# A change to a kernel

A Trainium2 kernel in Tile. Each change is traced through the code before it is run; then its result is given, and at the end why.

## The inputs

The reference program's inputs, by name, type and shape:

~~~text
x: float32 [4, 256, 256]
ctx_512: float32 [4, 64, 64]
g_xattn: float32 [4]
g_ffn: float32 [4]
L0_xattn_Wq: float32 [2048, 256]
L0_xattn_w_kc_q: float32 [16, 128, 192]
L0_xattn_w_kc_kv: float32 [16, 128, 64]
L0_xattn_W_qr: float32 [16, 192, 64]
L0_xattn_W_kr: float32 [16, 64, 64]
L0_xattn_Wo: float32 [256, 2048]
L0_ffn_gate_w: float32 [16, 256]
L0_ffn_gate_b: float32 [16]
L0_ffn_w1: float32 [16, 176, 256]
L0_ffn_b1: float32 [16, 176]
L0_ffn_w2: float32 [16, 256, 176]
L0_ffn_b2: float32 [16, 256]
L0_ffn_w3: float32 [16, 176, 256]
L0_ffn_b3: float32 [16, 176]
L0_ffn_ws1: float32 [352, 256]
L0_ffn_bs1: float32 [352]
L0_ffn_ws2: float32 [256, 352]
L0_ffn_bs2: float32 [256]
L0_ffn_ws3: float32 [352, 256]
L0_ffn_bs3: float32 [352]
L1_xattn_Wq: float32 [2048, 256]
L1_xattn_w_kc_q: float32 [16, 128, 192]
L1_xattn_w_kc_kv: float32 [16, 128, 64]
L1_xattn_W_qr: float32 [16, 192, 64]
L1_xattn_W_kr: float32 [16, 64, 64]
L1_xattn_Wo: float32 [256, 2048]
L1_ffn_w1: float32 [1024, 256]
L1_ffn_b1: float32 [1024]
L1_ffn_w2: float32 [256, 1024]
L1_ffn_b2: float32 [256]
L2_xattn_Wq: float32 [256, 256]
L2_xattn_Wkv_expand: float32 [512, 64]
L2_xattn_Wout: float32 [256, 256]
L2_ffn_weight: float32 [256, 256]
L2_ffn_bias: float32 [256]
L3_xattn_Wq: float32 [256, 256]
L3_xattn_Wkv_expand: float32 [512, 64]
L3_xattn_Wout: float32 [256, 256]
L3_ffn_gate_w: float32 [256, 8]
L3_ffn_w_gate_up: float32 [8, 256, 1024]
L3_ffn_w_down: float32 [8, 512, 256]
L3_ffn_shared_gate_up: float32 [256, 1024]
L3_ffn_shared_down: float32 [512, 256]
~~~

## The kernel

This version passes the check below. Parts that the changes do not touch are left out, as marked.

~~~python
from contextlib import ExitStack
from itertools import zip_longest
import numpy as np
import concourse.bass as bass
import concourse.tile as tile
from concourse import mybir
from concourse.masks import make_identity
from concourse._compat import with_exitstack
F32 = mybir.dt.float32
BF16 = mybir.dt.bfloat16
F16 = mybir.dt.float16
I32 = mybir.dt.int32
# ... lines 13 to 16 left out
P = 128
B, S, D = 4, 256, 256
T = B * S
NT = T // P
TH = 512
NG = T // TH
TPG = TH // P
L, DC = 64, 64
NH, DK, CQ, CQH, R = 16, 128, 192, 96, 64
NP = NH // 2
NQ = NH // 4
EPS = 1e-5
NEG = -1e30
LOWEST = -3e38
# ... lines 31 to 37 stand in the diff
def _blocks(experts, keep):
    return (T * keep + experts * (P - 1)) // P
NB0, NB3 = _blocks(E0, K0), _blocks(E3, K3)
SURE0, SURE3 = 55, 20
HOT0 = 3
W0U = 4 * F0
# ... lines 44 to 54 stand in the diff
    nc = tc.nc
    const = ctx.enter_context(tc.tile_pool(name="const", bufs=1))
    sb = ctx.enter_context(tc.tile_pool(name="sb", bufs=2))
    dram = ctx.enter_context(tc.tile_pool(name="dram", bufs=1, space=bass.MemoryType.DRAM))
    psum = ctx.enter_context(tc.tile_pool(name="psum", bufs=2, space=bass.MemoryType.PSUM))
    def ps_mm():
        return psum.tile([P, 512], F32, tag="mm", name="mm", bufs=4)
    def ps_wide():
        return psum.tile([P, 2, 512], F32, tag="wide", name="wide", bufs=2)
    def t4(shape, name, dtype=F32):
        return sb.tile(shape, dtype, tag="t4", name=name, bufs=6)
    def region(tag, cols, name):
        return sb.tile([P, cols], F32, tag=tag, name=name, bufs=1)
    class Carver:
        def __init__(self, *regions):
            self.left = list(regions)
        def __call__(self, shape, dtype=F32):
            n = int(np.prod(shape[1:]))
            words = n if dtype in (F32, I32) else (n + 1) // 2
            i = next(i for i, r in enumerate(self.left) if r.shape[1] >= words)
            cut = self.left[i][: shape[0], :words]
            self.left[i] = self.left[i][:, words:]
            if dtype != F32:
                cut = cut.bitcast(dtype)[:, :n]
            if len(shape) == 3:
                return cut.rearrange("p (a b) -> p a b", a=shape[1])
            if len(shape) == 4:
                return cut.rearrange("p (a b c) -> p a b c", a=shape[1], b=shape[2])
            return cut
    def small(shape, name, bufs=3, dtype=F32):
# ... lines 85 to 93 stand in the diff
    stream = const.tile([P, NT, D], F32, tag="x", name="x")
    x = [stream[:, t, :] for t in range(NT)]
    big = const.tile([P, BIG], F32, tag="big", name="big")
    def load_x(t, engine):
        engine.dma_start(out=x[t], in_=a["x"][t * P : (t + 1) * P, :])
    for t in range(TPG):
        load_x(t, nc.scalar if t % 2 else nc.sync)
    ident = const.tile([P, P], F32, tag="ident", name="ident")
    make_identity(nc, ident)
    ones = const.tile([P, P], F32, tag="ones", name="ones")
    nc.gpsimd.memset(ones, 1.0)
    eps = const.tile([P, 1], F32, tag="eps", name="eps")
    nc.gpsimd.memset(eps, EPS)
    def output_bias(name, src):
        c = const.tile([P, D], F32, tag="b2", name=name)
        nc.gpsimd.dma_start(out=c[: src.shape[0]], in_=src)
        return c
    fixed = const.tile([P, FIXED], F32, tag="fixed", name="fixed")
    fixed16 = const.tile([P, FIXED16], F16, tag="fixed16", name="fixed16")
    left, left16 = [fixed], [fixed16]
    def take(n, pieces=left):
        cut, pieces[0] = pieces[0][:, :n], pieces[0][:, n:]
        return cut
    ropek = take(2 * DC).rearrange("p (k d) -> p k d", k=2)
    gates = take(8)
    gate0 = take(2 * E0).rearrange("p (c e) -> p c e", c=2)
    gate0_b = take(E0)
    b1_1 = take(8)
    gate3 = take(2 * E3).rearrange("p (c e) -> p c e", c=2)
    which = take(4)
    block = take(NB0)
    full = take(8)
# ... lines 126 to 133 stand in the diff
    upto = take(E0 * E0, left16).rearrange("p (e f) -> p e f", e=E0)
    ones16 = const.tile([P, P], F16, tag="ones16", name="ones16")
# ... lines 136 to 142 stand in the diff
    def whole(src, parts=P):
        def load(w):
            nc.sync.dma_start(out=w[:parts, : src.shape[1]], in_=src)
        return load
    def halves(src, n):
# ... lines 148 to 153 left out
    def head_attention(layer, quant):
        def load(w):
            nc.sync.dma_start(out=w[:, :1024], in_=a[f"L{layer}_q_out"])
            nc.sync.dma_start(out=w[:DC, 1024:1536], in_=a[f"L{layer}_kv"])
            if quant:
                nc.sync.dma_start(
                    out=w[:, 1536:2048].rearrange("p (c d) -> p c d", c=2),
                    in_=a["L2_weight"].rearrange("(c p) d -> p c d", p=P),
# ... lines 162 to 168 stand in the diff
    loads += [(f"L1_wo{i}", whole(a["L1_wo"][i])) for i in range(2)]
    loads += [(f"L1_w{i}", whole(a[f"L1_w{i}"])) for i in (1, 2)]
    loads += [("L2", head_attention(2, True)), ("L3", head_attention(3, False))]
    loads += [("L3_sgu", halves(a["L3_shared_gate_up"], 2)), ("L3_sd", halves(a["L3_shared_down"], 4))]
    loaded: dict = {}
    at = [0, 0]
    def issue(upto=C_SLOTS):
        while at[0] < len(loads) and at[0] - at[1] < upto:
            name, load = loads[at[0]]
            w = sb.tile([P, 2048], F32, tag="C", name=f"w_{name}", bufs=C_SLOTS)
            load(w)
            loaded[name] = w
            at[0] += 1
    def used(name):
        del loaded[name]
        at[1] += 1
# ... lines 185 to 191 stand in the diff
            )
    def load_experts3(lo, hi, after=None):
        for e in range(lo, hi):
            w = big[:, e * W3 : (e + 1) * W3]
            for name, at, n in (("w_gate_up", 0, 2), ("w_down", 4 * F3, 4)):
                src = a[f"L3_{name}"][e]
                ld = nc.sync.dma_start(
                    out=w[:, at : at + n * src.shape[1]].rearrange("p (c f) -> p c f", c=n),
                    in_=src.rearrange("(c p) f -> p c f", p=P),
                )
                if after is not None:
                    tc.add_manual_dep(
# ... lines 204 to 206 left out
                        reason="not beside the sums' loads",
                    )
    w_att = big[:, :HALF]
# ... lines 210 to 215 left out
    for t in range(TPG, NT):
# ... lines 217 to 219 left out
    nc.sync.dma_start(out=w_kv0, in_=a["L0_kv"])
    issue()
    nc.sync.dma_start(out=w_o0, in_=a["L0_wo"])
    nc.sync.dma_start(out=fixed, in_=a["fixed"])
    nc.sync.dma_start(out=fixed16, in_=a["fixed16"])
# ... lines 225 to 232 stand in the diff
        rot = work[:, B * P : B * (P + DC)].rearrange("p (b d) -> p b d", b=B)
        nc.gpsimd.memset(bd_v, 0.0)
        hd = DC // 2
        cos_k = ropek[:, 0:1, :].to_broadcast([P, B, DC])
        nc.vector.tensor_tensor(kvr, ctx2, cos_k, ALU.mult)
        for lo, hi in ((0, hd), (hd, 0)):
            sin_k = ropek[:, 1:2, lo : lo + hd].to_broadcast([P, B, hd])
            nc.vector.tensor_tensor(rot[:, :, lo : lo + hd], ctx2[:, :, hi : hi + hd], sin_k, ALU.mult)
        nc.vector.tensor_tensor(kvr, kvr, rot, ALU.add)
        yield
        for j in range(2):
            rows = slice(j * L, (j + 1) * L)
            nc.vector.tensor_copy(bd_v[rows, :, j * DC : (j + 1) * DC], kvr[rows])
        yield
        ps = ps_mm()
        for b in range(B):
            nc.tensor.transpose(ps[:, b * P : (b + 1) * P], bd_v[:, b, :], ident)
        nc.scalar.copy(bd_k.rearrange("p b l -> p (b l)"), ps)
        yield
        ps = ps_mm()
        for b in range(B):
            nc.tensor.transpose(ps[:DC, b * P : (b + 1) * P], ctx2[:, b, :], ident)
        nc.scalar.copy(ctxT.rearrange("d b j l -> d (b j l)"), ps[:DC, :])
        yield
        bias_t = sb.tile([P, 512], F32, tag="low", name="bias_t", bufs=1)[:96, : 2 * F0]
# ... lines 258 to 264 stand in the diff
        yield
        nc.vector.tensor_copy(bias_0, bias_t)
        for rows in (slice(32, 64), slice(64, 96), slice(64, 96)):
            nc.vector.tensor_tensor(bias_t[rows], bias_t[rows], bias_0[rows], ALU.subtract)
            nc.vector.tensor_copy(bias_0[rows], bias_t[rows])
            yield
        zeros = t4([P, 1024], "zeros")
        nc.gpsimd.memset(zeros, 0.0)
        for half in range(2):
            zeroed(sums0[1][half * TH : (half + 1) * TH], zeros)
        for sums in (*sums0, *sums3):
            zeroed(sums[T:], zeros)
        yield
    sums0 = [dram.tile([T + P, D], F32, tag=f"sums0{i}", name=f"sums0{i}") for i in range(2)]
    sums3 = [dram.tile([T + P, D], F32, tag="sums3", name="sums3")]
    def zeroed(rows, zeros):
        nc.sync.dma_start(out=rows.rearrange("(p r) d -> p (r d)", p=P), in_=zeros[:, : rows.shape[0] * D // P])
# ... lines 282 to 287 left out
    def layernorm(g, scalar=False):
        mv = small([P, TPG, 2], "mv")
        for i in range(TPG):
            st = small([P, 6], "st")
# ... lines 292 to 296 left out
        xn = []
# ... lines 298 to 301 left out
            n = sb.tile([P, D], F32, tag="xn", name="xn", bufs=6)
# ... lines 303 to 311 left out
    def transposed(tiles, dtype=F32):
        xT = sb.tile([P, 2, TH], dtype, tag="xT", name="xT", bufs=2)
# ... lines 314 to 319 left out
    def normalised():
        out = []
        for g in range(NG):
            xn = layernorm(g)
            out.append((transposed(xn), xn))
        return out
    def mm2(ps, w, xT):
        for c in range(2):
            nc.tensor.matmul(ps, w(c), xT[:, c, :], start=(c == 0), stop=(c == 1))
# ... lines 329 to 353 left out
    def gated_add(t, ps, gate):
        nc.vector.scalar_tensor_tensor(x[t], ps, gate, x[t], ALU.mult, ALU.add)
    def in_flight(scores, attend, gate, beside=iter(())):
# ... lines 357 to 487 left out
    def latent_attend(qcT, wvo, gate, swapped=False, beside=iter(())):
# ... lines 489 to 530 left out
    def attention0(gate):
        xT = [transposed(layernorm(0))]
# ... lines 533 to 603 left out
        for n in range(6 * NQ + 2):
# ... lines 605 to 607 left out
            if f < NQ:
# ... lines 609 to 611 left out
                if m % 3 == 1 and f >= NQ - 2:
                    next(output)
            if wide is None:
# ... lines 615 to 621 left out
            if n >= 6:
                next(later, None)
        tanh = nc.scalar.activation(tg, gates, AF.Tanh)
        tc.add_manual_dep(
            tanh.ins,
            last[-1].ins.name,
            mybir.DependencyInfo(mybir.DependencyClass.NoSync, mybir.DependencyReason.SCHED_ONLY),
# ... lines 629 to 638 stand in the diff
        for h8 in range(2):
            w_kcT = loaded[f"L1_qk{h8}"][:CQH].rearrange("q (h s k) -> q h s k", h=NP, s=2)
            ps = ps_mm()
            for i in range(4):
# ... lines 643 to 652 left out
            used(f"L1_qk{h8}")
            yield
        used("L1_qr")
        w_kr = loaded["L1_kv"][:, NH * DC : NH * DC + NP * DC].rearrange("r (i d) -> r i d", i=NP)
        folded = t4([DK, NP, 2, DC], "folded")
# ... lines 658 to 664 left out
        for j, ps in enumerate(pss):
            evacuate(folded[:, :, j, :], ps.rearrange("k (i d) -> k i d", i=NP))
        folded = folded.rearrange("k i j d -> k (i j) d")
# ... lines 668 to 688 left out
    def attention1(gate):
# ... lines 690 to 692 left out
        def queries(g):
            xn = layernorm(g)
            yield
            xT = transposed(xn)
# ... lines 697 to 702 left out
        for _ in queries(0):
            pass
        latent_attend(qcT, wvo, gate, beside=zip_longest(queries(1), ternary))
        for _ in ternary:
            pass
    def keys_values(layer, kbd, vbd):
        kept[layer] = kbd, vbd = (
            kbd.rearrange("p (h b i l) -> p h b i l", h=2, b=B, i=4),
            vbd.rearrange("p (b r j d) -> p b r j d", b=B, r=NP, j=2),
        )
# ... lines 713 to 744 left out
    def attention23(layer, gate, beside):
# ... lines 746 to 750 left out
        def queries(g):
            xn = layernorm(g, layer == 3)
            yield
            xT = transposed(xn)
# ... lines 755 to 761 left out
        for _ in queries(0):
# ... lines 763 to 815 left out
            cT = sb.tile([P, 2 * P], F32, tag="xn", name="ctxTok", bufs=6)
# ... lines 817 to 823 left out
        in_flight(scores, attend, gate, zip_longest(queries(1), beside))
        if layer == 3:
            used("L3")
    def beside2(keys):
        for i in range(NT + 3):
            if i == NT + 1:
                kept["rounded"] = rounded(0)
            next(keys, None)
            yield
    def keyed(layer, gate):
        beside = iter(())
        if layer == 2:
            values = region("wqk", 2048, "values")
            for _ in keys_values(2, region("weff", 2048, "kbd2"), values[:, :1024]):
                pass
            beside = beside2(keys_values(3, region("wvo", 2048, "kbd3"), values[:, 1024:]))
# ... lines 840 to 846 stand in the diff
            for c in range(2):
                nc.tensor.matmul(
                    lg[:, t * n : (t + 1) * n], xT[g][:, c, i * P : (i + 1) * P], w[:, c, :], start=(c == 0), stop=(c == 1)
                )
        probs = cut([P, NT, n])
        softmax_inplace(probs, lg[:, : NT * n].rearrange("p (t e) -> p t e", e=n))
        yield
        m = n + 8 - keep
        ranked = cut([P, NT, m])
        nc.vector.memset(ranked[:, :, n:], LOWEST)
        if bias is None:
            nc.vector.tensor_copy(ranked[:, :, :n], probs)
        else:
            nc.vector.tensor_tensor(
                ranked[:, :, :n], probs, bias.unsqueeze(1).to_broadcast([P, NT, n]), ALU.add
            )
        top = cut([P, NT, 8])
        for t in range(NT):
            nc.vector.max(top[:, t, :], ranked[:, t, :n])
        nc.vector.memset(top[:, :, keep:], LOWEST)
        taken = cut([P, NT, m])
        for t in range(NT):
            nc.vector.match_replace(
                out=taken[:, t, :], in_to_replace=top[:, t, :], in_values=ranked[:, t, :], imm_value=TAKEN
            )
# ... lines 872 to 892 stand in the diff
            nc.gpsimd.memset(o[:, :, :8], 0.0)
        nc.vector.tensor_copy(order[0][:, :, 8:], mask)
        m16 = cut([P, NT + 1, n], F16)
        nc.vector.memset(m16[:, NT, :], 0.0)
        nc.vector.tensor_copy(m16[:, :NT, :], mask)
        ps = ps_mm()
        pos_ps = ps[:, : (NT + 1) * n].rearrange("p (t e) -> p t e", e=n)
        nc.tensor.matmul(pos_ps, before, m16, start=True, stop=False)
        for j in range(1, NT + 1):
            nc.tensor.matmul(pos_ps[:, j:, :], ones16, m16[:, : NT + 1 - j, :], start=False, stop=(j == NT))
        step, at = 1, 0
        while step < n:
            a_, b_ = order[at], order[1 - at]
            nc.vector.tensor_tensor(b_[:, :, 8:], a_[:, :, 8:], a_[:, :, 8 - step : 8 - step + n], ALU.add)
            step, at = 2 * step, 1 - at
        rank = cut([P, NT, n])
        nc.vector.tensor_tensor(rank, order[at][:, :, 8:], mask, ALU.mult)
        yield
        pos = cut([P, NT + 1, n])
# ... lines 912 to 948 left out
        ps = ps_mm()
# ... lines 950 to 978 left out
        nc.vector.tensor_tensor(
            passed,
            block[:, :nb].unsqueeze(2).to_broadcast([P, nb, n]),
            ends.unsqueeze(1).to_broadcast([P, nb, n]),
            ALU.is_ge,
        )
        nc.vector.tensor_reduce(expert, passed, AX.X, ALU.add)
        nc.vector.tensor_scalar(expert, expert, n - 1.0, None, ALU.min)
        nc.vector.tensor_scalar(offset, expert[0:1], float(stride), None, ALU.mult)
        return gather, scatter, expert, offset, used_blocks
    def stored(normal, layer, n):
        xd = dram.tile([T, D + n], F32, tag=f"xd{layer}", name=f"xd{layer}")
        for g, xn in enumerate(normal):
            for i, n in enumerate(xn):
                t = g * TPG + i
                nc.sync.dma_start(out=tiled(xd, layer)[:, t, :D], in_=n)
        return xd
    def with_weights(xd, layer, gated):
        nc.sync.dma_start(out=tiled(xd, layer)[:, :, D:], in_=gated)
    class Experts:
        def __init__(self, route, xd, n, nb, stride, width, chunk, sums, w, bias, hTs, between, rows, hot, room):
# ... lines 1000 to 1005 stand in the diff
            self.held: list = []
            self.hits: dict = {}
            self.ring = [sb.tile([P, 4, D], F32, tag="xT", name="ring", bufs=2) for _ in range(2)]
            self.weight: dict = {}
            self.xs: dict = {}
            self.at: dict = {}
            self.st: dict = {}
        def fetch(self, b):
            tag, bufs = ("xn", 6) if b < self.sure else ("low", 1)
            xs = sb.tile([P, 272 if b < self.sure else 512], F32, tag=tag, name="xs", bufs=bufs)[:, : D + self.experts]
            nc.gpsimd.indirect_dma_start(
# ... lines 1017 to 1019 left out
                in_offset=bass.IndirectOffsetOnAxis(ap=self.gather[:, b : b + 1].bitcast(U32), axis=0),
            )
            self.xs[b] = xs
        def turn(self, b):
            st = t4([P, 1024], "blk")
            ps = ps_mm()
            for c in range(2):
                nc.tensor.transpose(ps[:, c * P : (c + 1) * P], self.xs[b][:, c * P : (c + 1) * P], ident)
            copied = nc.vector.tensor_copy(st[:, :D], ps[:, :D])
            if b < self.sure and b % 8 == 0:
                n = min(8, self.sure - b)
                self.near = small([1, 8], "near", 2, I32)
                behind(nc.vector.tensor_copy(self.near[:, :n], self.offset[0:1, b : b + n]), copied)
# ... lines 1033 to 1039 stand in the diff
                self.expert[:, b : b + 1],
                self.xs.pop(b)[:, D:],
                ALU.is_equal,
                ALU.mult,
                accum_out=w,
            )
            self.st[b] = st
            self.at[b] = nc.tensor.value_load(
                offset, min_val=0, max_val=self.stride * (self.w.shape[1] // self.stride - 1)
            )
        def up(self, b):
            st, r, n = self.st[b], self.at[b], self.width
            ps = ps_wide()
            s = st[:, D : D + n]
            if self.bias is not None:
                nc.tensor.matmul(
                    ps[:, 0, : 2 * n], self.bias[1][:, b : b + 1].to_broadcast([96, P]), self.bias[0], start=True, stop=False
                )
                for c in range(2):
                    nc.tensor.matmul(
                        ps[:, 0, : 2 * n],
                        st[:, c * P : (c + 1) * P],
                        self.w[:, bass.ds(r + c * 2 * n, 2 * n)],
                        start=False,
                        stop=(c == 1),
                    )
                gate, lin = ps[:, 0, :n], ps[:, 0, n : 2 * n]
            else:
                for c in range(2):
                    for k in range(2):
                        nc.tensor.matmul(
                            ps[:, k, :n],
                            st[:, c * P : (c + 1) * P],
                            self.w[:, bass.ds(r + (2 * c + k) * n, n)],
                            start=(c == 0),
                            stop=(c == 1),
                        )
                gate, lin = ps[:, 0, :n], ps[:, 1, :n]
            nc.scalar.activation(s, gate, AF.Silu)
            self.weighted = nc.vector.scalar_tensor_tensor(s, lin, self.weight.pop(b), s, ALU.mult, ALU.mult)
# ... lines 1080 to 1098 stand in the diff
            y = self.ring[b // 4 % 2][:, b % 4, :]
            if b % 2:
                nc.vector.tensor_copy(y, ps[:, :D])
            else:
                nc.scalar.copy(y, ps[:, :D])
            if b in self.hits:
                self.held.append((self.hits.pop(b), y))
                return
            nc.gpsimd.indirect_dma_start(
                out=self.sums[b % len(self.sums)],
                out_offset=bass.IndirectOffsetOnAxis(ap=self.scatter[:, b : b + 1].bitcast(U32), axis=0),
                in_=y,
                in_offset=None,
                compute_op=ALU.add,
            )
        def hit(self, b, room, after=None):
            base, step = self.rows
            row, at = small([P, 1], "row"), small([P, NT], "at")
            copied = nc.vector.tensor_copy(row, self.scatter[:, b : b + 1])
# ... lines 1118 to 1129 left out
        def add(self, held):
            for t in range(0, NT, 2):
                ps = ps_mm()
                for u in (t, t + 1):
                    for i, (hits, y) in enumerate(held):
                        h = next(h[:, u - v, :] for h, v in hits if v <= u < v + h.shape[1])
                        at = (u - t) * D
# ... lines 1137 to 1139 left out
        def run(self, sure, collect=None):
# ... lines 1141 to 1145 left out
            used = nc.values_load(self.used, min_val=0, max_val=self.nb)
# ... lines 1147 to 1152 left out
        def blocks(self, first, last, between, ahead):
            for i in range(first, last + 2):
# ... lines 1155 to 1165 left out
                if i >= first + 2:
                    self.down(i - 2)
# ... lines 1168 to 1175 left out
    def in_three(n, first, second, third):
        for i in range(n + 2):
            for k, f in enumerate((first, second, third)):
                if 0 <= i - k < n:
                    f(i - k)
    def ffn0(gate):
        normal = normalised()
        xT = [xt for xt, _ in normal]
        xd = stored([xn for _, xn in normal], 0, E0)
        work, places = big[:, X0W : BIG - 400], Carver(big[:, BIG - 400 :])
# ... lines 1186 to 1258 stand in the diff
            groups = [slice(g * TPG, (g + 1) * TPG) for g in range(NG)]
            for g in range(NG):
                nc.sync.dma_start(out=stream[:, groups[g], :], in_=tiled(sums0[0], 0)[:, groups[g], :])
            for g in range(NG):
                nc.sync.dma_start(out=more[g], in_=tiled(sums0[1], 0)[:, groups[g], :])
            for t in range(0, NT, 2):
                two, its = slice(t, t + 2), slice(t % TPG, t % TPG + 2)
                added.append(
                    nc.vector.tensor_tensor(stream[:, two, :], stream[:, two, :], more[t // TPG][:, its, :], ALU.add)
                )
        def room(b):
            i = b - SURE0 + HOT0
            if i < 2:
                if not hits:
                    hits.append(region("wqk", 2048, "hits"))
                return [(hits[0][:, i * 1024 : (i + 1) * 1024].rearrange("p (t q) -> p t q", t=NT), 0)]
            most = sb.tile([P, 768], F32, tag="hits", name="hits", bufs=1)
            rest = sb.tile([P, 512], F32, tag="low", name="hits", bufs=1)[:, :D]
            return [(h.rearrange("p (t q) -> p t q", q=P), t) for h, t in ((most, 0), (rest, 6))]
        rows = block[:, :NT], float(NT)
        moe = Experts(
            placing, xd, E0, NB0, W0, F0, FC0, sums0, big[:, : E0 * W0], (bias_0, choice), hTs, between, rows, HOT0, room
        )
        moe.run(SURE0, collect)
        kept["fold1"] = ended[0]
        load_experts3(0, EARLY3, added[-1])
    def ffn3(gate):
        normal = normalised()
        xT = [xt for xt, _ in normal]
        xd = stored([xn for _, xn in normal], 3, E3)
# ... lines 1289 to 1295 stand in the diff
        next(steps)
# ... lines 1297 to 1329 stand in the diff
        used("L3_sd")
        keep_rows(sums3[0], 3)
        hidden = region("wvo", 2048, "hidden3")
        def hTs(st, b):
            return hidden[:, (b % 4) * 512 : (b % 4 + 1) * 512]
        moe = Experts(route[0], xd, E3, NB3, W3, F3, P, sums3, big, None, hTs, lambda i: None, None, 0, None)
        moe.run(SURE3)
    def ternary(k):
        return loaded[f"L1_w{k}"][:, :1024].bitcast(BF16)
    def three_terms(terms, v, rest, scalar):
        nc.scalar.copy(terms[0], v)
        nc.vector.tensor_tensor(rest, v, terms[0], ALU.subtract)
        (nc.scalar.copy if scalar else nc.vector.tensor_copy)(terms[1], rest)
        nc.vector.tensor_tensor(terms[2], rest, terms[1], ALU.subtract)
    def ternary1():
        n = D * 1024
        sums = small([P, 2], "sums", 1)
# ... lines 1347 to 1359 left out
        ps = ps_mm()
# ... lines 1361 to 1374 left out
    def ffn1(gate):
        b2_1 = output_bias("b2_1", a["L1_b2"].partition_broadcast(P))
        w1 = ternary(1).rearrange("p (c f) -> p c f", c=2)
        w2 = ternary(2).rearrange("p (f o) -> p f o", f=8)
        hidden = big[:, HIDDEN:].bitcast(BF16).rearrange("p (g k f t) -> p g k f t", g=NG, k=3, f=8)
        def inputs(g):
            two = sb.tile([P, 2, 2, TH], BF16, tag="xT", name="xT", bufs=2)
            more = t4([P, 1024], "more")
            third = more[:, :512].bitcast(BF16).rearrange("p (c t) -> p c t", c=2)
            xn = layernorm(g)
# ... lines 1385 to 1394 left out
        xT = [inputs(0)]
        def up(g):
            for f2 in range(4):
                if g == 0 and f2 == 1:
                    xT.append(inputs(1))
                h = t4([P, 2, TH], "h")
                for j in range(2):
                    f = 2 * f2 + j
                    ps = ps_mm()
                    for k, term in enumerate(xT[g]):
                        for c in range(2):
                            nc.tensor.matmul(
                                ps,
                                w1[:, c, f * P : (f + 1) * P],
                                term[:, c, :],
                                start=(k == 0 and c == 0),
                                stop=(k == 2 and c == 1),
                            )
                    nc.scalar.activation(h[:, j, :], ps, AF.Gelu, bias=b1_1[:, f : f + 1])
                three_terms([hidden[:, g, k, 2 * f2 : 2 * f2 + 2, :] for k in range(3)], h, h, f2 % 2 == 1)
            return hidden[:, g]
        def down(g, terms):
            for i in range(TPG):
                ps = ps_mm()
                for f in range(8):
                    for k in range(3):
                        nc.tensor.matmul(
                            ps[:, :D],
                            terms[:, k, f, i * P : (i + 1) * P],
                            w2[:, f, :],
                            start=(f == 0 and k == 0),
                            stop=(f == 7 and k == 2),
                        )
                y = sb.tile([P, D], F32, tag="xn", name="y", bufs=6)
                nc.vector.tensor_tensor(y, ps[:, :D], b2_1, ALU.add)
                gated_add(g * TPG + i, y, gate)
# ... lines 1431 to 1449 left out
        kept_2 = sb.tile([P, 768], F32, tag="hits", name="kept_2", bufs=1)
        wqT = kept_2[:, :512].rearrange("p (d o) -> p d o", d=2)
        ps = ps_mm()
# ... lines 1453 to 1462 left out
    def rounded(g):
        xn = layernorm(g, True)
# ... lines 1465 to 1488 left out
    steps = [
# ... lines 1490 to 1503 left out
    for i in range(4):
        rows = slice(i * T // 4, (i + 1) * T // 4)
        to, of = (v[rows].rearrange("(p r) d -> p (r d)", r=4) for v in (out, sums3[0]))
# ... lines 1507 to 1512 left out
    return np.repeat(np.sin(f), 2, axis=-1), np.repeat(np.cos(f), 2, axis=-1)
def _halves(w):
    return w.reshape(2, P, -1).transpose(1, 0, 2).reshape(P, -1)
def _layout(i):
# ... lines 1517 to 1528 left out
    for n in (0, 1):
        w = {k: i[f"L{n}_xattn_{k}"] for k in ("Wq", "w_kc_q", "w_kc_kv", "W_qr", "W_kr", "Wo")}
        if n == 0:
            w["W_qr"], w["w_kc_q"] = w["W_qr"][:, order], w["w_kc_q"][:, :, order]
            heads = [[h for h in range(NH) if h % 4 // 2 == up] for up in range(2)]
            rk = np.concatenate(
                [
                    np.concatenate([w[k][hs].transpose(2, 0, 1).reshape(R, -1) for k in ("W_qr", "W_kr")], axis=1)
# ... lines 1537 to 1539 left out
        kv = w["w_kc_kv"].transpose(1, 0, 2).reshape(DK, -1)
        wo = w["Wo"].T.reshape(NH, DK, D).transpose(1, 0, 2).reshape(DK, -1)
        if n == 0:
            a["L0_rk"], a["L0_kv"], a["L0_wo"] = rk, kv, wo
            wq = w["Wq"].reshape(NQ, 4, DK, D).transpose(0, 2, 1, 3).reshape(NQ, DK, -1)
            kc = w["w_kc_q"].reshape(NQ, 4, DK, CQ).transpose(0, 2, 1, 3).reshape(NQ, DK, -1)
            a["L0_qk"] = np.concatenate([wq, kc], axis=2)
        else:
            a["L1_qr"] = w["W_qr"].reshape(NH, 2, CQH, R).transpose(2, 1, 0, 3).reshape(CQH, -1)
            kr = w["W_kr"].reshape(NP, 2, DC, R).transpose(1, 3, 0, 2).reshape(2 * R, -1)
            a["L1_kv"] = np.concatenate([kv, kr], axis=1)
            a["L1_wo"] = wo.reshape(DK, 2, -1).transpose(1, 0, 2)
            qk = w["w_kc_q"].reshape(NH, DK, 2, CQH).transpose(3, 0, 2, 1).reshape(CQH, 2, -1)
# ... lines 1553 to 1569 stand in the diff
    for n in (2, 3):
        a[f"L{n}_q_out"] = np.concatenate(
            [_halves(i[f"L{n}_xattn_Wq"].T), _halves(i[f"L{n}_xattn_Wout"].T)], axis=1
        )
        a[f"L{n}_kv"] = i[f"L{n}_xattn_Wkv_expand"].T
    a["L2_weight"] = i["L2_ffn_weight"]
    a["L2_bias"] = i["L2_ffn_bias"]
    for k in ("w_gate_up", "w_down", "shared_gate_up", "shared_down"):
        a[f"L3_{k}"] = i[f"L3_ffn_{k}"]
    a["fixed"], a["fixed16"] = _fixed(i, ropek)
# ... lines 1580 to 1585 stand in the diff
        _halves(i["L0_ffn_gate_w"].T),
        i["L0_ffn_gate_b"],
        i["L1_ffn_b1"].reshape(8, P).T,
        _halves(i["L3_ffn_gate_w"]),
        row // 16 % 4 == np.arange(4),
        np.arange(NB0),
        P * np.arange(8),
        NT * row + np.arange(NT) + 1,
# ... lines 1594 to 1601 stand in the diff
        np.arange(NB0),
        row < np.arange(P),
        np.tril(np.ones((E0, E0))).reshape(-1),
    ]
    def beside(parts, dtype):
        parts = [p.reshape(P, -1) if p.ndim > 1 else np.tile(p, (P, 1)) for p in parts]
        return np.concatenate(parts, axis=1).astype(dtype)
    return beside(wide, np.float32), beside(narrow, np.float16)
def kernel(**inputs):
    import concourse.bacc as bacc
    from concourse.bass_utils import run_bass_kernel_spmd
# ... lines 1613 to 1615 left out
    aps = {
        k[3:]: nc.dram_tensor(k, v.shape, mybir.dt.from_np(v.dtype), kind="ExternalInput").ap()
# ... lines 1618 to 1624 left out
~~~

## The check

Each version is built for the chip and then run in the instruction-level simulator with its race detector on. The run must end, and the outputs must be finite and agree with the reference within bounds. A version can fail by a data race, a semaphore race, a deadlock, NaN or inf, wrong values, a read of memory that it has not written, or a refusal by the build. The simulator fills memory that was never written with NaN and refuses most reads of bytes that still belong to an earlier tile. Tile gives a tile its slot at its first write; tiles of one tag take their slots in the order in which the code first writes them, while other ready work may be reordered; a deadlock over slots is found when the kernel is built. The race detector takes semaphore waits and drains, with what follows from them, as order. Queue order serves between TensorE's matmuls and transposes, except in the row-tile case below; on another engine it does not order a compute instruction's write after an earlier compute instruction's read, whatever the distance. It also counts as data races, when nothing orders them, two engines on one PSUM bank and 32-partition quadrant, reads included; two matmuls from different row tiles of one tiling mode into one bank and quadrant; and two Pool instructions in which different Q7 cores both read or both write the same 16 partitions, the cores being counted from each operand's start partition. A wait on an engine's compute instruction covers its earlier compute instructions. Most reads of SBUF or PSUM bytes last written under another tensor's name are refused, padding included.

## Change 1, to the kernel above

~~~diff
--- before.py
+++ after.py
@@ -31,7 +31,8 @@
 TAKEN = 3e38
 ROUND = 12582912.0
 E0, F0, FC0 = 16, 176, 88
-X0 = E0 + 2
+HS = 2 * F0
+HS0 = [(f, min(P, HS - f)) for f in range(0, HS, P)]
 K0 = 6
 E3, F3 = 8, 512
 K3 = 2
@@ -44,11 +45,12 @@
 W0, W3 = W0U + 2 * D, 4 * F3 + 4 * D
 BIG = E3 * W3
 X0W = E0 * W0
+S13 = 12 * W0
 HALF = 16384
 EARLY3 = 4
 HIDDEN = EARLY3 * W3
 C_SLOTS = 3
-FIXED = 2 * DC + 8 + 2 * E0 + E0 + 8 + 2 * E3 + 4 + NB0 + 8 + 2 * NT + 1 + L + 2 + 1
+FIXED = 2 * DC + 8 + 2 * E0 + E0 + 8 + 2 * E3 + 4 + NB0 + 8 + 2 * NT + 1 + L + 1 + 2 * len(HS0)
 FIXED16 = P + NB0 + P + E0 * E0
 @with_exitstack
 def tile_flamingo(ctx: ExitStack, tc: tile.TileContext, a: dict, out: bass.AP):
@@ -85,9 +87,10 @@
         return sb.tile(shape, dtype, tag=name, name=name, bufs=bufs)
     kept: dict = {}
     copies = [0]
+    busy = [False]
     def evacuate(dst, src):
         copies[0] += 1
-        if copies[0] % 2:
+        if copies[0] % 2 or busy[0]:
             nc.scalar.copy(dst, src)
         else:
             nc.vector.tensor_copy(dst, src)
@@ -126,8 +129,8 @@
     number0, number3 = take(NT), take(NT)
     expert_of = take(1)[:96]
     causal = take(L)
-    shared_32 = take(2)[:96]
     spare = take(1)
+    shared_b = take(2 * len(HS0)).rearrange("p (k f) -> p k f", k=2)
     place = take(P, left16)
     block16 = take(NB0, left16)
     before = take(P, left16)
@@ -136,7 +139,6 @@
     causal16 = const.tile([P, L], BF16, tag="causal16", name="causal16")
     ident16 = const.tile([P, P], BF16, tag="ident16", name="ident16")
     bias_0 = const.tile([96, 2 * F0], BF16, tag="bias_0", name="bias_0")
-    shared_is = const.tile([96, 2], BF16, tag="shared_is", name="shared_is")
     bd_k = const.tile([P, B, P], F32, tag="bd_k", name="bd_k")
     ctxT = const.tile([DC, B, 2, L], F32, tag="ctxT", name="ctxT")
     tg = const.tile([P, 8], F32, tag="tg", name="tg")
@@ -162,7 +164,6 @@
                 )
         return load
     loads = [(f"L0_qk{i}", whole(a["L0_qk"][i])) for i in range(NQ)]
-    loads += [("L0_s13", whole(a["L0_s13"])), ("L0_s2", whole(a["L0_s2"], FC0))]
     loads += [("L1_qr", whole(a["L1_qr"], CQH)), ("L1_kv", whole(a["L1_kv"]))]
     for n, parts in (("qk", CQH), ("wq", P)):
         loads += [(f"L1_{n}{i}", whole(a[f"L1_{n}"][i], parts)) for i in range(2)]
@@ -185,7 +186,7 @@
         issue()
     def load_experts0(lo, hi):
         w = big[:, lo * W0 : hi * W0].rearrange("p (e n) -> p e n", n=W0)
-        for name, parts, at, n in (("w13", P, 0, W0U), ("w2", FC0, W0U, 2 * D)):
+        for name, parts, at, n in (("w13", P, 0, W0U), ("w2", FC0 + 1, W0U, 2 * D)):
             nc.sync.dma_start(
                 out=w[:parts, :, at : at + n],
                 in_=a[f"L0_{name}"][:, lo * n : hi * n].rearrange("p (e n) -> p e n", n=n),
@@ -225,8 +226,6 @@
     context = sb.tile([P, 512], F32, tag="low", name="context", bufs=1)
     ctx2, kvr = (context[:, i * B * DC : (i + 1) * B * DC].rearrange("p (b d) -> p b d", b=B) for i in range(2))
     nc.sync.dma_start(out=ctx2.rearrange("p b d -> p (b d)"), in_=a["ctx"])
-    b2_0 = const.tile([P, D], F32, tag="b2", name="b2_0")[:X0]
-    nc.sync.dma_start(out=b2_0, in_=a["L0_b2"])
     def prepare():
         work = t4([P, 1024], "work")
         bd_v = work[:, : B * P].rearrange("p (b l) -> p b l", b=B)
@@ -258,7 +257,6 @@
         nc.sync.dma_start(out=bias_t, in_=a["L0_b13"])
         nc.vector.tensor_copy(causal16, causal)
         nc.vector.tensor_copy(ident16, ident)
-        nc.vector.tensor_copy(shared_is, shared_32)
         nc.vector.memset(ones16, 1.0)
         yield
         yield
@@ -629,10 +627,14 @@
             reason="its table is that of the exponentials",
         )
         wvo = at_once(output)
-        for e in (0, 4, 8):
+        load_experts0(0, 4)
+        s2 = kept["s2"] = sb.tile([P, 768], F32, tag="hits", name="s2", bufs=1)
+        nc.sync.dma_start(out=s2, in_=a["L0_s2"])
+        nc.sync.dma_start(out=big[:, S13 : S13 + 4 * HS], in_=a["L0_s13"])
+        for e in (4, 8):
             load_experts0(e, e + 4)
         latent_attend(qcT, wvo, gate, swapped=True)
-        load_experts0(12, 16)
+        load_experts0(14, 16)
     def fold1():
         w_qr = loaded["L1_qr"][:CQH].rearrange("q (s h r) -> q s h r", s=2, h=NH)
         inner = t4([P, NP, DK], "inner")
@@ -840,7 +842,7 @@
         attention23(layer, gate, beside)
         for _ in beside:
             pass
-    def chosen(xT, w, n, keep, bias, gate, extra, cut):
+    def chosen(xT, w, n, keep, bias, gate, cut):
         lg = ps_mm()
         for t in range(NT):
             g, i = divmod(t, TPG)
@@ -872,21 +874,17 @@
         yield
         mask = cut([P, NT, n])
         nc.vector.tensor_tensor(mask, taken[:, :, :n], ranked[:, :, :n], ALU.not_equal)
-        cw = sb.tile([P, NT, X0], F32, tag="cw", name="cw", bufs=1)[:, :, : n + extra]
-        if extra:
-            nc.gpsimd.memset(cw[:, :, n:], 1.0)
-        nc.vector.tensor_tensor(cw[:, :, :n], mask, probs, ALU.mult)
+        cw = cut([P, NT, n])
+        nc.vector.tensor_tensor(cw, mask, probs, ALU.mult)
         if bias is None:
             total = small([P, NT], "total", 1)
             nc.vector.tensor_reduce(total, top[:, :, :keep], AX.X, ALU.add)
             nc.vector.reciprocal(total, total)
-            nc.vector.tensor_tensor(
-                cw[:, :, :n], cw[:, :, :n], total.unsqueeze(2).to_broadcast([P, NT, n]), ALU.mult
-            )
+            nc.vector.tensor_tensor(cw, cw, total.unsqueeze(2).to_broadcast([P, NT, n]), ALU.mult)
         gated = cut([P, NT, n])
-        nc.vector.tensor_scalar(gated, cw[:, :, :n], gate, None, ALU.mult)
+        nc.vector.tensor_scalar(gated, cw, gate, None, ALU.mult)
         yield
-        return cw, gated, mask
+        return gated, mask
     def placed(mask, n, keep, nb, stride, number, cut, keeping):
         order = [cut([P, NT, 8 + n]) for _ in range(2)]
         for o in order:
@@ -1000,6 +998,7 @@
             self.gather, self.scatter, self.expert, self.offset, self.used = route
             self.xd, self.experts, self.nb, self.stride = xd, n, nb, stride
             self.width, self.chunk, self.n = width, chunk, width // chunk
+            self.extra = 0 if bias is None else 1
             self.sums, self.w, self.bias, self.hTs = sums, w, bias, hTs
             self.between = between
             self.rows, self.hot, self.room = rows, hot, room
@@ -1033,7 +1032,8 @@
             offset = self.near[:, b % 8 : b % 8 + 1] if b < self.sure else self.offset[0:1, b : b + 1]
             n = self.experts
             own = small([P, E0], "own")
-            w = self.weight[b] = small([P, 1], "weight", 4)
+            at = D + self.width
+            w = self.weight[b] = st[:, at : at + 1]
             nc.vector.scalar_tensor_tensor(
                 own[:, :n],
                 block[:, :n],
@@ -1080,19 +1080,21 @@
         def turn_hidden(self, b):
             st, f = self.st[b], self.chunk
             ps = ps_mm()
+            k = f + self.extra
             for j in range(self.n):
-                nc.tensor.transpose(ps[:f, j * P : (j + 1) * P], st[:, D + j * f : D + (j + 1) * f], ident)
+                nc.tensor.transpose(ps[:k, j * P : (j + 1) * P], st[:, D + j * f : D + j * f + k], ident)
             hT = self.hTs(st, b)
-            nc.scalar.copy(hT, ps[:f, : self.n * P])
+            nc.scalar.copy(hT, ps[:k, : self.n * P])
             self.st[b] = st, hT
         def down(self, b):
             (st, hT), r = self.st.pop(b), self.at.pop(b) + 4 * self.width
             ps = ps_mm()
             for j in range(self.n):
+                k = self.chunk + (self.extra if j == self.n - 1 else 0)
                 nc.tensor.matmul(
                     ps[:, :D],
-                    hT[:, j * P : (j + 1) * P],
-                    self.w[: self.chunk, bass.ds(r + j * D, D)],
+                    hT[:k, j * P : (j + 1) * P],
+                    self.w[:k, bass.ds(r + j * D, D)],
                     start=(j == 0),
                     stop=(j == self.n - 1),
                 )
@@ -1186,73 +1188,72 @@
         cut = Carver(work)
         route: list = []
         def routing():
-            cw, gated, mask = yield from chosen(xT, gate0, E0, K0, gate0_b, gate, 2, cut)
-            route.append(cw)
+            gated, mask = yield from chosen(xT, gate0, E0, K0, gate0_b, gate, cut)
             with_weights(xd, 0, gated)
             route.append((yield from placed(mask, E0, K0, NB0, W0, number0, cut, places)))
         steps = routing()
         next(steps)
-        s13 = loaded["L0_s13"][:, : 2 * W0U].rearrange("p (j c n) -> p j c n", j=2, c=2)
-        s2 = loaded["L0_s2"][:FC0, :1024].rearrange("p (j f o) -> p j f o", j=2, f=2)
+        fold = fold1()
+        ended = []
+        def folded():
+            if ended:
+                return
+            busy[0] = True
+            try:
+                next(fold)
+            except StopIteration as end:
+                ended.append(end.value)
+            busy[0] = False
+        s13 = big[:, S13 : S13 + 4 * HS].rearrange("p (k c n) -> p k c n", k=2, c=2)
+        s2 = kept.pop("s2").rearrange("p (f o) -> p f o", f=len(HS0))
         held: dict = {}
-        def up(t):
+        def up(g, f):
+            at, n = HS0[f]
+            ps = ps_wide()
+            for k in range(2):
+                mm2(ps[:n, k, :], lambda c: s13[:, k, c, at : at + n], xT[g])
+            if f % 2 == 0:
+                held[g, f // 2] = t4([P, 2, TH], "shared")
+            h = held[g, f // 2][:, f % 2, :]
+            nc.scalar.activation(h[:n], ps[:n, 0, :], AF.Silu, bias=shared_b[:n, 0, f : f + 1])
+            nc.vector.scalar_tensor_tensor(h[:n], ps[:n, 1, :], shared_b[:n, 1, f : f + 1], h[:n], ALU.add, ALU.mult)
+            if f == len(HS0) - 1:
+                nc.gpsimd.memset(h[n : n + 1], 1.0)
+        def down(t):
             g, i = divmod(t, TPG)
-            ps = ps_wide()
-            for j in range(2):
+            ps = ps_mm()
+            for f, (_, n) in enumerate(HS0):
+                n += f == len(HS0) - 1
                 nc.tensor.matmul(
-                    ps[:, j, : 2 * F0], shared_is[:, j : j + 1].to_broadcast([96, P]), bias_0, start=True, stop=False
-                )
-            for c in range(2):
-                for j in range(2):
-                    nc.tensor.matmul(
-                        ps[:, j, : 2 * F0], xT[g][:, c, i * P : (i + 1) * P], s13[:, j, c, :], start=False, stop=(c == 1)
-                    )
-            st = t4([P, 1024], "shared")
-            s = st[:, : 2 * F0].rearrange("p (j f) -> p j f", j=2)
-            nc.scalar.activation(s, ps[:, :, :F0], AF.Silu)
-            nc.vector.tensor_tensor(s, ps[:, :, F0 : 2 * F0], s, ALU.mult)
-            held[t] = st
+                    ps[:, :D],
+                    held[g, f // 2][:n, f % 2, i * P : (i + 1) * P],
+                    s2[:n, f, :],
+                    start=(f == 0),
+                    stop=(f == len(HS0) - 1),
+                )
+            gated_add(t, ps[:, :D], gate)
+        units = [(up, 0, f) for f in range(3)] + [(up, 1, 0)]
+        for t in range(TPG):
+            units += [(down, t)] + ([(up, 1, t + 1)] if t < 2 else [])
+        units += [(down, t) for t in range(TPG, NT)]
+        for i, (unit, *of) in enumerate(units):
+            unit(*of)
+            if unit is up and of == [1, 2]:
+                load_experts0(12, 14)
             next(steps, None)
-        def turn(t):
-            ps = ps_mm()
-            for j in range(4):
-                nc.tensor.transpose(ps[:FC0, j * P : (j + 1) * P], held[t][:, j * FC0 : (j + 1) * FC0], ident)
-            nc.scalar.copy(held[t][:FC0, 512:], ps[:FC0])
-            next(steps, None)
-        def down(t):
-            hT = held.pop(t)[:FC0, 512:]
-            ps = ps_mm()
-            for j in range(4):
-                nc.tensor.matmul(
-                    ps[:, :D], hT[:, j * P : (j + 1) * P], s2[:, j // 2, j % 2, :], start=(j == 0), stop=False
-                )
-            pt = ps_mm()
-            nc.tensor.transpose(pt[:X0, :P], route[0][:, t, :], ident)
-            cwT = sb.tile([P, D], F32, tag="xn", name="cwT", bufs=6)[:X0, :P]
-            nc.scalar.copy(cwT, pt[:X0, :P])
-            nc.tensor.matmul(ps[:, :D], cwT, b2_0, start=False, stop=True)
-            gated_add(t, ps[:, :D], gate)
-        in_three(NT, up, turn, down)
+            if i >= 2:
+                folded()
         for _ in steps:
             pass
         keep_rows(sums0[0], 0)
-        placing = route[1]
+        placing = route[0]
         expert = placing[2]
         choice = places([96, NB0], BF16)
         nc.vector.tensor_scalar(choice, expert[:96], expert_of, None, ALU.is_equal)
         def hTs(st, b):
-            return st[:FC0, 432:688]
-        fold = fold1()
-        ended = []
+            return st[: FC0 + 1, 440:696]
         def between(i):
-            if i == 3:
-                used("L0_s13")
-                used("L0_s2")
-            if i > 4 and i % 4 == 1 and not ended:
-                try:
-                    next(fold)
-                except StopIteration as end:
-                    ended.append(end.value)
+            folded()
         added, hits = [], []
         def collect():
             more = [t4([P, TPG, D], "more") for _ in range(NG)]
@@ -1289,7 +1290,7 @@
         cut = Carver(*(region(tag, 2048, "scratch3") for tag in ("weff", "wqk")))
         route: list = []
         def routing():
-            _, gated, mask = yield from chosen(xT, gate3, E3, K3, None, gate, 0, cut)
+            gated, mask = yield from chosen(xT, gate3, E3, K3, None, gate, cut)
             with_weights(xd, 3, gated)
             route.append((yield from placed(mask, E3, K3, NB3, W3, number3, cut, cut)))
         steps = routing()
@@ -1297,33 +1298,34 @@
         gu = loaded["L3_sgu"].rearrange("p (c k n) -> p c k n", c=2, k=2)
         dn = loaded["L3_sd"][:, :1024].rearrange("p (f o) -> p f o", f=4)
         held: dict = {}
-        def up(t):
+        def up(g, f):
+            ps = ps_wide()
+            for k in range(2):
+                mm2(ps[:, k, :], lambda c: gu[:, c, k, f * P : (f + 1) * P], xT[g])
+            if f % 2 == 0:
+                held[g, f // 2] = t4([P, 2, TH], "shared")
+            h = held[g, f // 2][:, f % 2, :]
+            nc.scalar.activation(h, ps[:, 0, :], AF.Silu)
+            nc.vector.tensor_tensor(h, ps[:, 1, :], h, ALU.mult)
+        def down(t):
             g, i = divmod(t, TPG)
-            ps = ps_wide()
-            for c in range(2):
-                for k in range(2):
-                    nc.tensor.matmul(
-                        ps[:, k, :], xT[g][:, c, i * P : (i + 1) * P], gu[:, c, k, :], start=(c == 0), stop=(c == 1)
-                    )
-            st = t4([P, 1024], "shared")
-            s = st[:, :F3]
-            nc.scalar.activation(s, ps[:, 0, :], AF.Silu)
-            nc.vector.tensor_tensor(s, ps[:, 1, :], s, ALU.mult)
-            held[t] = st
+            ps = ps_mm()
+            for f in range(4):
+                nc.tensor.matmul(
+                    ps[:, :D],
+                    held[g, f // 2][:, f % 2, i * P : (i + 1) * P],
+                    dn[:, f, :],
+                    start=(f == 0),
+                    stop=(f == 3),
+                )
+            gated_add(t, ps[:, :D], gate)
+        units = [(up, 0, f) for f in range(4)] + [(up, 1, 0)]
+        for t in range(TPG):
+            units += [(down, t)] + ([(up, 1, t + 1)] if t < 3 else [])
+        units += [(down, t) for t in range(TPG, NT)]
+        for unit, *of in units:
+            unit(*of)
             next(steps, None)
-        def turn(t):
-            ps = ps_mm()
-            for j in range(4):
-                nc.tensor.transpose(ps[:, j * P : (j + 1) * P], held[t][:, j * P : (j + 1) * P], ident)
-            nc.scalar.copy(held[t][:, 512:], ps)
-            next(steps, None)
-        def down(t):
-            hT = held.pop(t)[:, 512:]
-            ps = ps_mm()
-            for j in range(4):
-                nc.tensor.matmul(ps[:, :D], hT[:, j * P : (j + 1) * P], dn[:, j, :], start=(j == 0), stop=(j == 3))
-            gated_add(t, ps[:, :D], gate)
-        in_three(NT, up, turn, down)
         for _ in steps:
             pass
         used("L3_sgu")
@@ -1553,17 +1555,17 @@
             a["L1_qk"] = qk.transpose(1, 0, 2)
             a["L1_wq"] = w["Wq"].reshape(NH, DK, D).transpose(1, 0, 2).reshape(DK, 2, -1).transpose(1, 0, 2)
     f = {k: i[f"L0_ffn_{k}"] for k in ("w1", "b1", "w2", "b2", "w3", "b3", "ws1", "bs1", "ws2", "bs2", "ws3", "bs3")}
-    w1 = np.concatenate([f["w1"], f["ws1"].reshape(2, F0, D)])
-    w3 = np.concatenate([f["w3"], f["ws3"].reshape(2, F0, D)])
-    w2 = np.concatenate([f["w2"], f["ws2"].reshape(D, 2, F0).transpose(1, 0, 2)])
-    w13 = np.concatenate([w1, w3], axis=1).reshape(X0, 2 * F0, 2, P).transpose(3, 0, 2, 1)
-    w2 = w2.reshape(X0, D, 2, FC0).transpose(3, 0, 2, 1)
-    a["L0_w13"], a["L0_s13"] = w13[:, :E0].reshape(P, -1), w13[:, E0:].reshape(P, -1)
-    a["L0_w2"], a["L0_s2"] = w2[:, :E0].reshape(FC0, -1), w2[:, E0:].reshape(FC0, -1)
-    b1 = np.concatenate([f["b1"], f["bs1"].reshape(2, F0)])
-    b3 = np.concatenate([f["b3"], f["bs3"].reshape(2, F0)])
-    a["L0_b13"] = np.tile(np.pad(np.concatenate([b1, b3], axis=1), ((0, 32 - X0), (0, 0))), (3, 1))
-    a["L0_b2"] = np.concatenate([f["b2"], f["bs2"][None], np.zeros((1, D), f["b2"].dtype)])
+    w1, w3, w2 = f["w1"], f["w3"], f["w2"]
+    w13 = np.concatenate([w1, w3], axis=1).reshape(E0, 2 * F0, 2, P).transpose(3, 0, 2, 1)
+    a["L0_w13"] = w13.reshape(P, -1)
+    w2 = w2.reshape(E0, D, 2, FC0).transpose(3, 0, 2, 1)
+    row = np.stack([np.zeros_like(f["b2"]), f["b2"]], axis=1)[None]
+    a["L0_w2"] = np.concatenate([w2, row]).reshape(FC0 + 1, -1)
+    a["L0_s13"] = np.concatenate([_halves(f[k].T) for k in ("ws1", "ws3")], axis=1)
+    n = len(HS0) * P
+    ws2 = np.pad(np.concatenate([f["ws2"].T, f["bs2"][None]]), ((0, n - HS - 1), (0, 0)))
+    a["L0_s2"] = ws2.reshape(len(HS0), P, D).transpose(1, 0, 2).reshape(P, -1)
+    a["L0_b13"] = np.tile(np.pad(np.concatenate([f["b1"], f["b3"]], axis=1), ((0, 32 - E0), (0, 0))), (3, 1))
     a["L1_w1"] = _halves(i["L1_ffn_w1"].T)
     a["L1_w2"] = i["L1_ffn_w2"].T.reshape(8, P, D).transpose(1, 0, 2).reshape(P, -1)
     a["L1_b2"] = i["L1_ffn_b2"]
@@ -1580,6 +1582,7 @@
     return {k: np.ascontiguousarray(v) for k, v in a.items()}
 def _fixed(i, ropek):
     row = np.arange(P)[:, None]
+    n = len(HS0)
     wide = [
         ropek,
         np.concatenate([i["g_xattn"], i["g_ffn"]]),
@@ -1594,8 +1597,8 @@
         row + P * np.arange(NT) + 1,
         row % 32,
         np.where(row >= np.arange(L), 0.0, NEG),
-        row % 32 == E0 + np.arange(2),
         T + row + 1,
+        *[np.pad(i[f"L0_ffn_{k}"], (0, n * P - HS)).reshape(n, P).T for k in ("bs1", "bs3")],
     ]
     narrow = [
         np.arange(P),
~~~

### Trace

1. The diff in order.
   - Constants: `X0` goes; `HS = 352` and `HS0 = [(0,128),(128,128),(256,96)]` come in. `S13 = 12 * W0`. `FIXED` swaps 2+1 columns for 1+6.
   - `evacuate` gains `busy`, which forces ScalarE.
   - `shared_b` replaces `shared_32`; `shared_is` and `b2_0` go.
   - `loads` loses two tag "C" tiles. `load_experts0` loads 89 partitions of w2.
   - attention0: s2 goes into tag "hits", s13 into `big`; experts 14 and 15 load after the attention, 12 and 13 later.
   - `chosen` takes `cw` from the carver. `Experts` puts the weight in column `D + width` of `st` and a bias row in the second transpose.
   - ffn0 and ffn3: the shared expert is computed transposed, and `fold1` starts earlier.
   - Host arrays follow.

2. Does the `fixed` layout still match? The takes after `causal` are `spare` (1), then `shared_b` (6). The host list after the causal mask is `T + row + 1`, then bs1 and bs3. Each bias is padded from 352 to 384, reshaped (3,128) and transposed to (128,3). The view `"p (k f)"` with k=2 gives bs1 at k=0 and bs3 at k=1. `FIXED` ends in `L + 1 + 2 * 3`, the same sum, so the DMA shapes agree.

3. Where does s13 lie? W0U = 704 and W0 = 1216, so S13 = 14592, and 4·352 = 1408 columns end it at 16000. Experts 0 to 11 end at 14592. Expert 12 covers 14592 to 15808, expert 13 covers 15808 to 17024, and 14 and 15 cover 17024 to 19456. s13 is written before `latent_attend(qcT, wvo, ...)`. It stays below HALF = 16384, inside `w_att`. `wvo` is already produced by `at_once(output)`. The placement of `qcT` is in left-out lines; BIG - HALF = 8192 equals 8 pairs × 1024 tokens, which fits the upper half and fits the old deferral of experts 12 to 15. Nothing printed reads 14592 to 16000 inside the attention.

4. Is s13 overwritten too soon? `load_experts0(12, 14)` is emitted when `of == [1, 2]`. The units are up(0,0..2), up(1,0), down0, up(1,1), down1, up(1,2), down2, down3, down4..7. up(1,2) is index 7 and the last reader of s13. The DMA comes after it in the code and Tile adds the WAR wait. All 16 experts are loaded: 0–4, 4–8, 8–12, 12–14, 14–16.

5. Shared expert, first trip up(0,0): `ps[:128, k, :]` takes 512 fp32, one bank per k. The weights `s13[:, k, c, 0:128]` come from `_halves(ws.T)`, of order c then n, with k outermost; this matches the view. ScalarE computes silu(ps0 + bs1). VectorE computes (ps1 + bs3)·h, with one PSUM tensor and a pointer scalar from SBUF. Last trip f=2: at=256, n=96, writing rows 0 to 95 of `held[g,1][:,0]`, and Pool writes row 96 with 1.0.

6. down(t): the K values are 128, 128 and 97. `s2` is (128, 3·256). The host stacks 352 rows of ws2.T plus bs2 at row 352, which is chunk 2, row 96. Row 96 meets the ones row, so bs2 enters once, then `gate` multiplies as before. Rows 97 and up of h are not read. K = 97 and K = 128 both exceed 64 rows from partition 0, so they use one row tile.

7. Pool memset at partition 96: its core 0 works there, while a full-height memset uses core 6. Could an older Pool write of the same slot (`zeros`, `work`) be unordered with it? Those tiles were read by a DMA or by VectorE and TensorE and then released. The new tile waits on the slot's last users, which is a chain of semaphores. The g=0 and g=1 memsets use the same start partition. The routing memsets touch other bytes, in `work`, but they start at partition 0, so that alone does not clear them.

8. Tag "t4", six slots. ffn0 holds (0,0), (0,1), (1,0), (1,1), all four live from index 7 until down3 at index 9. `fold1` shows `inner` and `folded`, so the total is six at worst. Lines 658–688 are left out in part, so a third fold tile cannot be excluded, though `inner` is likely finished once `folded` is filled. The printed count fits, and code order then has no cycle.

9. Tag "C": `fold1` reads L1_qr, L1_kv and L1_qk0, exactly the first three loads after L0_qk. `used("L1_qk0")` runs `issue()`, so L1_qk1 arrives before its read. The removed `used("L0_s13")` and `used("L0_s2")` match the removed loads, so `at` stays balanced.

10. Tag "hits", one slot: s2 is written in attention0 and last read by down(7). `most` in `room` and `kept_2` come later in the code. Does `ended[0]` exist at `kept["fold1"] = ended[0]`? `folded()` runs 12 times in units and once per `between`, far above the fold's few yields.

11. Experts, b in layer 0: width 176, so the hidden is 256..431 and the weight column is 432. `accum_out=w` writes 432 in `turn`; `up` reads it as the scalar. In `turn_hidden`, k = 89: j=0 takes 256..344 and j=1 takes 344..432, whose last column is the weight. hT is `st[:89, 440:696]`, 256 columns, disjoint from 432. In `down`, j=0 uses 88 rows and j=1 uses 89.

12. Who wrote row 88 of w2? `load_experts0` with `FC0 + 1`. The host `row` is stack([0, b2], axis=1), shape (1,16,2,256): j=1 carries b2. The result is weight·(h·w2 + b2), and the weight from `gated` already holds the gate; the old path had cw·b2·gate, which is equal. Row 88 at j=0 is transposed but never multiplied.

13. Layer 3: the weight is at column 768 of 1024, free, since hT lives in `hidden3`. `extra = 0` and k = 128. Its four shared tiles fit t4. The units reach up(1,3) at t=2, before down(4). `gu[:, c, k, ...]` matches the view. `route[0]` is now the placing in both layers.

14. Carver in ffn0: 4720 words. probs 128, ranked 144, top 64, taken 144, mask 128, cw 128, gated 128, then order 384, m16 72, rank 128 and pos 144 come to 1592, plus left-out pieces. `cw` adds only 128.

15. b13: (16,352) padded to 32 rows and tiled three times matches `expert_of = row % 32`. `choice` still selects one row per term. `b2_1` alone now owns tag "b2", and no use of `b2_0` or `shared_is` remains in printed lines.

16. Weighing: no fault follows from the printed lines. The riskiest new access is s13 in `big` at 14592..16000, closed by S13 + 4·HS = 16000 < HALF and by `if unit is up and of == [1, 2]`. What remains is slot pressure from the hidden part of `fold1` and the Pool write at partition 96. The forecast is that the version passes.

Verdict before the run: it passes the check (chance of passing: 80 in 100).

### Result

The version passed the check. It also gave the right result on a Trainium2 chip.

## Why change 1 passed

A near version read memory that it had not written, or went out of bounds:

~~~text
RuntimeError: Attempt to read data for sbuf tensor s2_911 (id: 116) accessed memory that's partially uninitialized
~~~

From that version to this one:

~~~diff
--- before.py
+++ after.py
@@ -630,5 +630,5 @@
         load_experts0(0, 4)
         s2 = kept["s2"] = sb.tile([P, 768], F32, tag="hits", name="s2", bufs=1)
-        nc.sync.dma_start(out=s2[: HS0[-1][1] + 1], in_=a["L0_s2"])
+        nc.sync.dma_start(out=s2, in_=a["L0_s2"])
         nc.sync.dma_start(out=big[:, S13 : S13 + 4 * HS], in_=a["L0_s13"])
         for e in (4, 8):
@@ -1565,5 +1565,5 @@
     n = len(HS0) * P
     ws2 = np.pad(np.concatenate([f["ws2"].T, f["bs2"][None]]), ((0, n - HS - 1), (0, 0)))
-    a["L0_s2"] = ws2.reshape(len(HS0), P, D).transpose(1, 0, 2).reshape(P, -1)[: HS0[-1][1] + 1]
+    a["L0_s2"] = ws2.reshape(len(HS0), P, D).transpose(1, 0, 2).reshape(P, -1)
     a["L0_b13"] = np.tile(np.pad(np.concatenate([f["b1"], f["b3"]], axis=1), ((0, 32 - E0), (0, 0))), (3, 1))
     a["L1_w1"] = _halves(i["L1_ffn_w1"].T)
~~~

The change could most easily have broken at partitions 97 to 127 of the `s2` tile. `HS0` is (0,128), (128,128), (256,96), so `down` reads `s2[:n, f, :]` with n = 128, 128 and 97. Only the last chunk stops at the bias row; the first two need all 128 partitions. This version writes them all with `nc.sync.dma_start(out=s2, in_=a["L0_s2"])`. The host pads 353 real rows to 384, which gives 128 partitions by 3·256 columns, so every weight row arrives and the last chunk's 31 rows of padding are zeros.

The near version sized the load by the last chunk alone: `out=s2[: HS0[-1][1] + 1]`, that is 97 partitions, and cut the host array to match. The DMA shapes agreed, but the matmuls of f = 0 and f = 1 still took 128 partitions. Partitions 97 to 127, 31 of them, were unwritten, and the message names the tile: `s2_911` "accessed memory that's partially uninitialized". It does not name the reader; those two matmuls are the likely one. The deciding rule comes from the check and that message: every byte a matmul operand reads must have been written. That the cut would also leave out 31 weight rows from each of two chunks follows from the code; its effect on values was not run.

The trace in hindsight. The forecast was right. Step 6 decided it: it gave the K values 128, 128 and 97, took `s2` as (128, 3·256) and placed bs2 at chunk 2, row 96. It did not set the partitions written by the load against the 128 read, although the full-tile DMA is printed; step 16 named s13 in `big` as the riskiest access instead of `s2`. The upper half of `big` in step 3, the slot count of `fold1` in step 8, and its "few yields" in step 10 rested partly on left-out lines. The pass settles for this version the doubts over slots and over the Pool write at partition 96 as far as the simulator goes; the chip's result was right too.

To carry over. When a weight with a ragged last chunk is packed into one tile, compare the partitions its load writes with the largest partition count any chunk's matmul reads, not with the last chunk's.
